# Softmax denominator accumulation in the attention block: separate rotating accumulator, new slots for the sums and their evacuation

A Trainium2 kernel in raw Bass, reviewed for correctness before it was run.

## The reference

~~~python
import numpy as np
import jax
import jax.numpy as jnp
def _softmax(x, axis=-1):
    return jax.nn.softmax(x, axis=axis)
def _gelu(x):
    return jax.nn.gelu(x, approximate=True)
def _silu(x):
    return jax.nn.silu(x)
def _sigmoid(x):
    return jax.nn.sigmoid(x)
def _layernorm(x, axis=-1, eps=1e-05):
    m = jnp.mean(x, axis=axis, keepdims=True)
    v = jnp.var(x, axis=axis, keepdims=True)
    return (x - m) / jnp.sqrt(v + eps)
def _scatter_add(tgt, idx, src, axis=0):
    return tgt.at[idx].add(src)
def _segment_sum(src, seg, n):
    return jax.ops.segment_sum(src, seg, n)
kernel_name = 'mk_seq_preln_d1_jaxref_r2_464dff'
def setup_inputs(seed: int=0):
    np.random.seed(seed)
    _w = jnp.asarray
    def _L0_attn_setup():
        import jax, jax.numpy as jnp
        import numpy as np
        NUM_HEAD = 16
        D_Q = 256
        D_KV = 256
        ROPE_BASE = 10000.0
        def _cos_sin(seq_len, dim):
            pos = jnp.arange(seq_len, dtype=jnp.float32)[:, None]
            ids = jnp.arange(dim // 2, dtype=jnp.float32)
            theta = ROPE_BASE ** (-2.0 * ids) / (dim // 2)
            r = pos * theta[None, :]
            return (jnp.cos(r), jnp.sin(r))
        def _rope(x, cos, sin):
            b, s, d = x.shape
            xv = x.reshape(b, s, d // 2, 2)
            x0, x1 = (xv[..., 0], xv[..., 1])
            out = jnp.stack([x0 * cos - x1 * sin, x1 * cos + x0 * sin], axis=-1)
            return out.reshape(b, s, d)
        key = jax.random.key(seed)
        ks = jax.random.split(key, 10)
        d_model, d_q, d_kv = (512, D_Q, D_KV)
        b, s = (2, 1024)
        w = lambda k, i, o: jax.random.normal(k, (i, o), dtype=jnp.float32) * 0.02
        return {'x': jax.random.normal(ks[0], (b, s, d_model), dtype=jnp.float32), 'Wd_q_w': w(ks[1], d_model, d_q), 'Wd_q_b': jnp.zeros((d_q,), jnp.float32), 'Wu_q_w': w(ks[2], d_q, d_model), 'Wu_q_b': jnp.zeros((d_model,), jnp.float32), 'Wq_r_w': w(ks[3], d_q, d_model), 'Wq_r_b': jnp.zeros((d_model,), jnp.float32), 'Wk_r_w': w(ks[4], d_model, d_model), 'Wk_r_b': jnp.zeros((d_model,), jnp.float32), 'Wd_kv_w': w(ks[5], d_model, d_kv), 'Wd_kv_b': jnp.zeros((d_kv,), jnp.float32), 'Wu_k_w': w(ks[6], d_kv, d_model), 'Wu_k_b': jnp.zeros((d_model,), jnp.float32), 'Wu_v_w': w(ks[7], d_kv, d_model), 'Wu_v_b': jnp.zeros((d_model,), jnp.float32), 'Wo_w': w(ks[8], d_model, d_model), 'Wo_b': jnp.zeros((d_model,), jnp.float32)}
    _L0_attn_in = _L0_attn_setup()
    def _L0_ffn_setup():
        import jax, jax.numpy as jnp
        import numpy as np
        DIM = 512
        def _reference_tuple_inner(x, W_r, W_k, W_v, mu_r, mu_k):
            B, T, C = x.shape
            x_prev = jnp.concatenate([jnp.zeros((B, 1, C), x.dtype), x[:, :-1, :]], axis=1)
            xr = mu_r * x + (1.0 - mu_r) * x_prev
            xk = mu_k * x + (1.0 - mu_k) * x_prev
            r = jax.nn.sigmoid(jnp.einsum('btc,dc->btd', xr, W_r))
            k = jnp.einsum('btc,dc->btd', xk, W_k)
            k_act = jnp.square(jax.nn.relu(k))
            out = r * jnp.einsum('btc,dc->btd', k_act, W_v)
            new_state = x[:, -1, :]
            return (out, new_state)
        key = jax.random.key(seed)
        ks = jax.random.split(key, 6)
        B, T, C = (8, 1024, DIM)
        x = jax.random.normal(ks[0], (B, T, C), dtype=jnp.float32)
        s = 1.0 / np.sqrt(C)
        W_r = jax.random.uniform(ks[1], (C, C), jnp.float32, -s, s)
        W_k = jax.random.uniform(ks[2], (C, C), jnp.float32, -s, s)
        W_v = jax.random.uniform(ks[3], (C, C), jnp.float32, -s, s)
        mu_r = jax.random.uniform(ks[4], (C,), jnp.float32)
        mu_k = jax.random.uniform(ks[5], (C,), jnp.float32)
        return {'x': x, 'W_r': W_r, 'W_k': W_k, 'W_v': W_v, 'mu_r': mu_r, 'mu_k': mu_k}
    _L0_ffn_in = _L0_ffn_setup()
    _d = {'L0_attn_x': _L0_attn_in['x'], 'L0_attn_Wd_q_w': _L0_attn_in['Wd_q_w'], 'L0_attn_Wd_q_b': _L0_attn_in['Wd_q_b'], 'L0_attn_Wu_q_w': _L0_attn_in['Wu_q_w'], 'L0_attn_Wu_q_b': _L0_attn_in['Wu_q_b'], 'L0_attn_Wq_r_w': _L0_attn_in['Wq_r_w'], 'L0_attn_Wq_r_b': _L0_attn_in['Wq_r_b'], 'L0_attn_Wk_r_w': _L0_attn_in['Wk_r_w'], 'L0_attn_Wk_r_b': _L0_attn_in['Wk_r_b'], 'L0_attn_Wd_kv_w': _L0_attn_in['Wd_kv_w'], 'L0_attn_Wd_kv_b': _L0_attn_in['Wd_kv_b'], 'L0_attn_Wu_k_w': _L0_attn_in['Wu_k_w'], 'L0_attn_Wu_k_b': _L0_attn_in['Wu_k_b'], 'L0_attn_Wu_v_w': _L0_attn_in['Wu_v_w'], 'L0_attn_Wu_v_b': _L0_attn_in['Wu_v_b'], 'L0_attn_Wo_w': _L0_attn_in['Wo_w'], 'L0_attn_Wo_b': _L0_attn_in['Wo_b'], 'L0_ffn_W_r': _L0_ffn_in['W_r'], 'L0_ffn_W_k': _L0_ffn_in['W_k'], 'L0_ffn_W_v': _L0_ffn_in['W_v'], 'L0_ffn_mu_r': _L0_ffn_in['mu_r'], 'L0_ffn_mu_k': _L0_ffn_in['mu_k']}
    _x0 = _d['L0_attn_x']
    _d['L0_attn_x'] = jax.random.normal(jax.random.fold_in(jax.random.key(seed), 1), (8, 1024, 512), dtype=_x0.dtype)
    del _x0
    return _d
def reference(L0_attn_x, L0_attn_Wd_q_w, L0_attn_Wd_q_b, L0_attn_Wu_q_w, L0_attn_Wu_q_b, L0_attn_Wq_r_w, L0_attn_Wq_r_b, L0_attn_Wk_r_w, L0_attn_Wk_r_b, L0_attn_Wd_kv_w, L0_attn_Wd_kv_b, L0_attn_Wu_k_w, L0_attn_Wu_k_b, L0_attn_Wu_v_w, L0_attn_Wu_v_b, L0_attn_Wo_w, L0_attn_Wo_b, L0_ffn_W_r, L0_ffn_W_k, L0_ffn_W_v, L0_ffn_mu_r, L0_ffn_mu_k):
    def _L0_attn_ref(x, Wd_q_w, Wd_q_b, Wu_q_w, Wu_q_b, Wq_r_w, Wq_r_b, Wk_r_w, Wk_r_b, Wd_kv_w, Wd_kv_b, Wu_k_w, Wu_k_b, Wu_v_w, Wu_v_b, Wo_w, Wo_b):
        import jax, jax.numpy as jnp
        import numpy as np
        NUM_HEAD = 16
        D_Q = 256
        D_KV = 256
        ROPE_BASE = 10000.0
        def _cos_sin(seq_len, dim):
            pos = jnp.arange(seq_len, dtype=jnp.float32)[:, None]
            ids = jnp.arange(dim // 2, dtype=jnp.float32)
            theta = ROPE_BASE ** (-2.0 * ids) / (dim // 2)
            r = pos * theta[None, :]
            return (jnp.cos(r), jnp.sin(r))
        def _rope(x, cos, sin):
            b, s, d = x.shape
            xv = x.reshape(b, s, d // 2, 2)
            x0, x1 = (xv[..., 0], xv[..., 1])
            out = jnp.stack([x0 * cos - x1 * sin, x1 * cos + x0 * sin], axis=-1)
            return out.reshape(b, s, d)
        b, s, d_model = x.shape
        h = NUM_HEAD
        hd = d_model // h
        scale = jnp.sqrt(jnp.float32(h + D_KV + D_Q))
        def heads(t):
            return t.reshape(b, s, h, hd).transpose(0, 2, 1, 3)
        cos, sin = _cos_sin(s, d_model)
        ct_q = x @ Wd_q_w + Wd_q_b
        qt_c = heads(ct_q @ Wu_q_w + Wu_q_b)
        qt_r = heads(_rope(ct_q @ Wq_r_w + Wq_r_b, cos, sin))
        query = qt_c + qt_r
        ct_kv = x @ Wd_kv_w + Wd_kv_b
        kt_c = heads(ct_kv @ Wu_k_w + Wu_k_b)
        kt_r = heads(_rope(x @ Wk_r_w + Wk_r_b, cos, sin))
        key = kt_c + kt_r
        value = heads(ct_kv @ Wu_v_w + Wu_v_b)
        attn = jnp.einsum('bhqd,bhkd->bhqk', query, key) / scale
        attn = jax.nn.softmax(attn, axis=-1)
        out = jnp.einsum('bhqk,bhkd->bhqd', attn, value)
        out = out.transpose(0, 2, 1, 3).reshape(b, s, d_model)
        return out @ Wo_w + Wo_b
    def _L0_ffn_ref(x, W_r, W_k, W_v, mu_r, mu_k):
        import jax, jax.numpy as jnp
        import numpy as np
        DIM = 512
        def _reference_tuple_inner(x, W_r, W_k, W_v, mu_r, mu_k):
            B, T, C = x.shape
            x_prev = jnp.concatenate([jnp.zeros((B, 1, C), x.dtype), x[:, :-1, :]], axis=1)
            xr = mu_r * x + (1.0 - mu_r) * x_prev
            xk = mu_k * x + (1.0 - mu_k) * x_prev
            r = jax.nn.sigmoid(jnp.einsum('btc,dc->btd', xr, W_r))
            k = jnp.einsum('btc,dc->btd', xk, W_k)
            k_act = jnp.square(jax.nn.relu(k))
            out = r * jnp.einsum('btc,dc->btd', k_act, W_v)
            new_state = x[:, -1, :]
            return (out, new_state)
        return _reference_tuple_inner(x, W_r, W_k, W_v, mu_r, mu_k)[0]
    x = L0_attn_x
    x = x + _L0_attn_ref(_layernorm(x, axis=-1), L0_attn_Wd_q_w, L0_attn_Wd_q_b, L0_attn_Wu_q_w, L0_attn_Wu_q_b, L0_attn_Wq_r_w, L0_attn_Wq_r_b, L0_attn_Wk_r_w, L0_attn_Wk_r_b, L0_attn_Wd_kv_w, L0_attn_Wd_kv_b, L0_attn_Wu_k_w, L0_attn_Wu_k_b, L0_attn_Wu_v_w, L0_attn_Wu_v_b, L0_attn_Wo_w, L0_attn_Wo_b)
    x = x + _L0_ffn_ref(_layernorm(x, axis=-1), L0_ffn_W_r, L0_ffn_W_k, L0_ffn_W_v, L0_ffn_mu_r, L0_ffn_mu_k)
    return x
_drawn_inputs = setup_inputs
def setup_inputs(seed=0):
    import zlib
    import numpy as np
    out = dict(_drawn_inputs(seed))
    spreads = {'L0_attn_Wd_q_b': (0.0, 0.8),
     'L0_attn_Wu_q_b': (0.0, 0.8),
     'L0_attn_Wq_r_b': (0.0, 0.8),
     'L0_attn_Wk_r_b': (0.0, 2.0),
     'L0_attn_Wd_kv_b': (0.0, 0.519),
     'L0_attn_Wu_k_b': (0.0, 2.0),
     'L0_attn_Wu_v_b': (0.0, 0.396),
     'L0_attn_Wo_b': (0.0, 0.1)}
    factors = {'L0_attn_Wd_q_w': 8.0,
     'L0_attn_Wu_q_w': 8.0,
     'L0_attn_Wq_r_w': 8.0,
     'L0_attn_Wk_r_w': 8.0,
     'L0_attn_Wd_kv_w': 8.0,
     'L0_attn_Wu_k_w': 8.0,
     'L0_attn_Wu_v_w': 3.708,
     'L0_ffn_W_r': 3.147,
     'L0_ffn_mu_r': 6.487}
    for name, (base, spread) in spreads.items():
        noise = np.random.default_rng([zlib.crc32(name.encode()), seed]).standard_normal(out[name].shape)
        drawn = base * np.exp(spread * noise) if base else spread * noise
        out[name] = jnp.asarray(drawn.astype(out[name].dtype))
    for name, factor in factors.items():
        out[name] = (out[name] * factor).astype(out[name].dtype)
    return out
~~~

## The kernel before

This version passed the check below.

Parts that the change does not touch are left out, as marked.

~~~python
import itertools
from contextlib import ExitStack
import concourse.bass as bass
from concourse import mybir
F32 = mybir.dt.float32
F32R = mybir.dt.float32r
ALU = mybir.AluOpType
ACT = mybir.ActivationFunctionType
AX = mybir.AxisListType.X
B, S, D, H = 8, 1024, 512, 16
DL = 256
HD = D // H
P = 128
FC = D // P
LC = DL // P
HG = P // HD
NG = B * FC
CH = 512
TPC = CH // P
CPB = S // CH
KT = S // P
EPS = 1e-5
SCALE = float(H + DL + DL) ** -0.5
SWAP = [i ^ 1 for i in range(32)]
def is_first(c):
    return type(c) is int and c == 0
def fold_block(nc, sem, t, w, att, drams, load_x):
    (wdq_d, wdkv_d, wuq_d, wqr_d, wuk_d, wuv_d, wkr_d, bdq_d, bdkv_d, buq_d, bqr_d, buk_d, bkr_d, buv_d,
     cos_d, sin_d, ident_d) = drams
    with ExitStack() as ctx:
        def sb(name, shape, dt=F32):
            return ctx.enter_context(nc.sbuf_tensor(name, shape, dt))
# ... lines 33 to 48 left out
        ps_a = [ctx.enter_context(nc.psum_tensor(f"fold_a{i}", [P, D], F32)) for i in range(2)]
        ps_y = [ctx.enter_context(nc.psum_tensor(f"fold_y{i}", [P, D], F32)) for i in range(2)]
        ps_b = ctx.enter_context(nc.psum_tensor("fold_bias", [P, D], F32))
        ps_v = ctx.enter_context(nc.psum_tensor("fold_vbias", [P, D], F32))
# ... lines 53 to 70 left out
        FIRST = 3
        n_loads = [16 * FIRST, 16 * (len(loads) - FIRST)]
        @block.sync
        def _(sp):
            for n, (dst, src) in enumerate(loads):
                sp.dma_start(dst[:], src).then_inc(loaded[0 if n < FIRST else 1], 16)
            load_x(sp)
        @block.tensor
# ... lines 79 to 127 left out
        def _(dve):
            nc.vector.memset(att["k"][0][ROWS:ROWS + 1, :, :].bitcast(F32), 1.0)
            nc.vector.memset(att["ones"][:], 1.0).then_inc(att["ones_done"], 1)
            for part in ("rot_hi", "rot_lo"):
                nc.vector.memset(w[part][:, :, 2 * HD:P].bitcast(F32), 0.0)
            nc.vector.memset(bd_cols[:], 1.0).then_inc(bias_sb, 1)
            for i in range(3 * FC):
# ... lines 135 to 148 left out
                elif kind == 1:
                    kf = k_full[:, c % 2, :]
                    nc.vector.tensor_copy(kf[:, 0:HD], a[:, 0:HD])
                    nc.vector.tensor_tensor(kf[:, HD:D], a[:, HD:D], wkr[:, c, HD:D], ALU.add).then_inc(k_sum, 1)
                    dve.wait_ge(k_sum, c + 1)
                    dve.wait_ge(hi_done, i + 1)
# ... lines 155 to 164 left out
            nc.vector.tensor_tensor(t["bk"][:, :], ps_b[:, 2 * FC:3 * FC], buk[:, :], ALU.add)
            nc.vector.tensor_tensor(t["bv"][:, :], ps_v[:, :], buv[:, :], ALU.add).then_inc(bias_sb, 1)
            dve.wait_ge(bias_sb, 2)
            for total, rot, row in ((t["bq"], rot_q, 0), (t["bk"], rot_k, HD)):
# ... lines 169 to 173 left out
NQ = S // CH
QT = CH // P
ROWS = 3 * HD
MR = 4
HALF_TILES = HG * QT
KCS = S // CH
def tiles(half, first, last):
    return [(half, j, kc) for j in range(first, last) for kc in range(KCS)]
USE = tiles(0, 0, HALF_TILES) + tiles(1, 0, 1) + [(0, HALF_TILES, 0)] + tiles(1, 1, HALF_TILES) + [(1, HALF_TILES, 0)]
USES = len(USE)
STEPS = USES
ROWS_AT = [USE.index((half, HALF_TILES, 0)) for half in range(2)]
BANK = [sum(j < HALF_TILES for _, j, _ in USE[:u]) % MR for u in range(USES)]
EARLIER = [max(v for v in range(-USES, u) if BANK[v] == BANK[u]) for u in range(USES)]
LOADS = 3 * NQ + 3
# ... lines 189 to 202 left out
def max_product(nc, pe, att, banks, ident, m, r, loads, u):
# ... lines 204 to 207 left out
    if j == HALF_TILES:
        pe.wait_ge(att["m_rows"], m * 2 + half + 1)
        nc.tensor.transpose(bank[0:HALF_TILES, 0:P], att["row_max"][:, half, :], ident[:]).then_inc(att["m_scored"], 1)
        return
    if u == 0:
        pe.wait_ge(att["loaded"][r], 16 * LOADS * loads)
    h, q = divmod(j, QT)
    nc.tensor.matmul(bank[:, :], att["q"][r][0:ROWS, half, h, q * P:(q + 1) * P],
                     att["k"][r][0:ROWS, h, kc * CH:(kc + 1) * CH], start=True, stop=True).then_inc(att["m_scored"], 1)
def max_reduce(nc, dve, att, banks, m, u):
    half, j, kc = USE[u]
# ... lines 219 to 236 left out
def project_block(nc, sem, held, t, w, x_v, x_in, x_loaded, att, grouped, scratch):
    qh_d, ql_d, kh_d, kl_d, v_d = scratch
    ITEMS = [("q", 1), ("q", 2), ("q", 3), ("k", 1), ("k", 2), ("k", 3), ("q", 0), ("k", 0)] + [("v", s) for s in range(TPC)]
    NI = len(ITEMS)
    STORED = 2 * FC
    PLAIN = STORED - 2
    RING = 4
    TR = 2
    TURNS = {3: (0, 1), 5: (2, 3)}
    AFTER = [2] * 7 + [3] * 5
    ENDS = list(itertools.accumulate(FC - 1 + a for a in AFTER))
    assert ENDS[-1] == STEPS - 1
    with ExitStack() as ctx:
        def sb(name, shape, dt=F32):
            return ctx.enter_context(nc.sbuf_tensor(name, shape, dt))
# ... lines 252 to 265 left out
        turned = ctx.enter_context(nc.psum_tensor("ps_turned", [P, TR, CH], F32))
        rotated_too = ctx.enter_context(nc.psum_tensor("ps_rotated", [P, 2, CH], F32))
# ... lines 268 to 270 left out
        ps_p = [ctx.enter_context(nc.psum_tensor(f"ps_p{i}", [P, CH], F32)) for i in range(RING)]
# ... lines 272 to 336 left out
        def _(pe):
# ... lines 338 to 360 left out
            def item(c, par, n, between):
# ... lines 362 to 365 left out
                elif n < RING + PLAIN:
                    pe.wait_ge(lo_done, c * STORED + n - RING + 1)
                else:
                    pe.wait_ge(g0_done, c * 2 + n - RING - PLAIN + 1)
                out = ps_p[n % RING][:, :]
                if kind == "v":
                    hi, lo, ts_ = xT_hi[par], xT_lo[par], slice(g * P, (g + 1) * P)
                    for f in range(FC):
                        nc.tensor.matmul(out, hi[:, f, ts_], w["v_hi"][:, f, :], start=f == 0, stop=False)
                        nc.tensor.matmul(out, hi[:, f, ts_], w["v_lo"][:, f, :], start=False, stop=False)
                        m = nc.tensor.matmul(out, lo[:, f, ts_], w["v_hi"][:, f, :], start=False, stop=f == FC - 1)
                        if f < FC - 1:
                            between()
                else:
                    m = features(out, par, kind, slice(g * P, (g + 1) * P), between)
                m.then_inc(proj, 1)
            def body(i, last):
                for par in range(CPB):
                    c = i * CPB + par
                    pe.wait_ge(xlo_done, c * FC + FC)
                    final = last and par == CPB - 1
                    todo = list(range(STEPS - 1)) if final else []
                    def maxima(count):
                        for _ in range(count if todo else 0):
                            max_product(nc, pe, att, ps_m, t["ident"], 0, 0, 1, todo.pop(0))
                    rotated(c, par, lambda: None)
# ... lines 392 to 402 left out
            with pe.Fori(1, last_i) as i:
                body(i, False)
            body(last_i, True)
            max_product(nc, pe, att, ps_m, t["ident"], 0, 0, 1, STEPS - 1)
        @block.scalar
        def _(act):
            def x_hi(c, par, f):
                act.wait_ge(transposed, c * FC + f + 1)
                if f == 0 and not (type(c) is int and c < CPB):
                    act.wait_ge(proj, (c - CPB) * NI + NI)
                nc.scalar.copy(xT_hi[par][:, f, :], ps_t[f % TR][:, :]).then_inc(xhi_done, 1)
# ... lines 414 to 418 left out
            def high(c, n):
                kind, g = ITEMS[n]
                act.wait_ge(proj, c * NI + n + 1)
                if n >= RING or not is_first(c):
                    act.wait_ge(stored[n % RING], 32 * (c * (STORED // RING) + n // RING))
                bias = t["bq"] if kind == "q" else t["bk"]
                nc.scalar.activation(st_hi[:, n % RING, :], ps_p[n % RING][:, :], ACT.Identity,
                                     bias=bias[:, g:g + 1]).then_inc(hi_done, 1)
            def body(i, last):
                for par in range(CPB):
                    c = i * CPB + par
                    rot(c)
                    for n in range(PLAIN):
                        high(c, n)
                        if not (last and par == CPB - 1):
                            for f in TURNS.get(n, ()):
                                x_hi(c + 1, 1 - par, f)
# ... lines 436 to 443 left out
            with act.Fori(1, last_i) as i:
                body(i, False)
            body(last_i, True)
        @block.gpsimd
        def _(pool):
            nc.gpsimd.memset(minus_half[:], -0.5).then_inc(half_set, 1)
            pool.wait_ge(half_set, 1)
            def inv_std(c):
                pool.wait_ge(ln_step, c * 3 + 3)
                nc.gpsimd.tensor_tensor(rstd[:, :], rstd[:, :], minus_half[:, :], ALU.pow).then_inc(rstd_done, 1)
            nc.gpsimd.memset(y_sum[:], 0.0).then_inc(rot_zero, 1)
            pool.wait_ge(rot_zero, 1)
            def body(i, last):
                for par in range(CPB):
                    c = i * CPB + par
                    cs = slice(par * CH, (par + 1) * CH)
                    pool.wait_ge(rot_swap, c + 1)
                    nc.gpsimd.tensor_tensor(y_cos[:, :], y_rot[:, :], t["cos"][:, cs], ALU.mult)
                    nc.gpsimd.tensor_tensor(y_swap[:, :], y_swap[:, :], t["sin"][:, cs], ALU.mult).then_inc(rot_mul, 1)
                    pool.wait_ge(rot_mul, c + 1)
                    if not is_first(c):
                        pool.wait_ge(g0_done, c * 2)
                    for k in range(2):
                        rows = slice(k * HD, (k + 1) * HD)
                        p_ = nc.gpsimd.tensor_tensor(y_sum[0:HD, k, :], y_cos[rows, :], y_swap[rows, :], ALU.add)
                        p_.then_inc(rot_sum, 1)
                        pool.wait_ge(rot_sum, c * 2 + k + 1)
                    if not (last and par == CPB - 1):
                        inv_std(c + 1)
            inv_std(0)
            body(0, False)
            with pool.Fori(1, last_i) as i:
                body(i, False)
            body(last_i, True)
        @block.vector
        def _(dve):
            def norm(c, par, loads):
# ... lines 481 to 490 left out
                dve.wait_ge(ln_step, c * 3 + 2)
                nc.vector.tensor_scalar(rstd[:, :], mv[:, :, 1], EPS, None, ALU.add).then_inc(ln_step, 1)
                dve.wait_ge(rstd_done, c + 1)
                for s in range(TPC):
# ... lines 495 to 501 left out
            def low(c, n):
                kind, g = ITEMS[n]
                bias = t["bq"] if kind == "q" else t["bk"]
                dve.wait_ge(hi_done, c * STORED + n + 1)
                nc.vector.scalar_tensor_tensor(st_lo[:, n % RING, :], ps_p[n % RING][:, :], bias[:, g:g + 1],
                                               st_hi[:, n % RING, :], ALU.add, ALU.subtract).then_inc(lo_done, 1)
            def group0_sum(c, k):
                n = PLAIN + k
                bias = t["bq"] if k == 0 else t["bk"]
                dve.wait_ge(proj, c * NI + n + 1)
                dve.wait_ge(rot_sum, c * 2 + k + 1)
                if not is_first(c):
                    dve.wait_ge(lo_done, (c - 1) * STORED + n + 1)
                nc.vector.scalar_tensor_tensor(g0[:, k, :], ps_p[n % RING][:, :], bias[:, 0:1],
                                               y_sum[:, k, :], ALU.add, ALU.add).then_inc(g0_done, 1)
            def group0_low(c, k):
                n = PLAIN + k
# ... lines 519 to 521 left out
            def v_tile(c, s):
# ... lines 523 to 526 left out
                nc.vector.tensor_tensor(st_v[:, s, :], ps_p[n % RING][:, :], t["bv"][:, :],
                                        ALU.add).then_inc(v_done, 1)
            def after(c, n):
                if n < PLAIN:
                    low(c, n)
                elif n < STORED:
                    group0_sum(c, n - PLAIN)
                else:
                    if n == STORED:
                        group0_low(c, 0)
                        group0_low(c, 1)
                    v_tile(c, n - STORED)
            def body(i, last):
                for par in range(CPB):
                    c = i * CPB + par
                    more = not (last and par == CPB - 1)
                    dve.wait_ge(rot_y, c + 1)
                    if not is_first(c):
                        dve.wait_ge(rot_sum, c * 2)
                    dve.sem_inc(held, 1)
                    nc.vector.stream_shuffle(y_swap[:, :], y_rot[:, :], SWAP).then_inc(rot_swap, 1)
                    if more:
                        norm(c + 1, 1 - par, i + 1 + par)
                    if last and par == CPB - 1:
                        for n in range(NI):
                            begun = ENDS[n - 1] if n else 0
                            uses = range(begun, ENDS[n])
                            max_reduce(nc, dve, att, ps_m, 0, uses[0])
                            if n >= 1:
                                after(c, n - 1)
                            for u in uses[1:]:
                                max_reduce(nc, dve, att, ps_m, 0, u)
                        after(c, NI - 1)
                        max_reduce(nc, dve, att, ps_m, 0, USES - 1)
                        return
                    for n in range(NI):
                        after(c, n)
                        for f in TURNS.get(n, ()):
                            x_lo(c + 1, 1 - par, f)
            norm(0, 0, 1)
            for f in range(FC):
                x_lo(0, 0, f)
            body(0, False)
            with dve.Fori(1, last_i) as i:
                body(i, False)
            body(last_i, True)
def attend_block(nc, sem, held, t, att, scratch, o_d, l_d):
    KB = 2
    ROUNDS = KT // KB
    UNITS = NQ * ROUNDS
    UT = KB * HG
    TILES = UNITS * UT
    SR = 3
    PR = 3
    ADDS = ROUNDS + 1
    SUMMED = [3]
    SUMS = len(SUMMED)
    RUN = TILES + NQ
    L_AT = 3 * UT
    HALF_RUN = ROUNDS * UT + 1
    assert RUN % SR == 0 and R3 * UNITS % PR == 0
    def is_last(n):
        return type(n) is int and n == NG - 1
    def place(e):
        return e + (e >= L_AT) + (e >= L_AT + ROUNDS * UT)
    def l_place(n, qc):
        return RUN if is_last(n) and qc == NQ - 1 else L_AT + (qc + 1) * HALF_RUN
    def taken(n, v):
        if is_first(n):
            return v + (v < L_AT)
        return n * RUN + v
    with ExitStack() as ctx:
        def sb(name, shape, dt=F32):
            return ctx.enter_context(nc.sbuf_tensor(name, shape, dt))
        for r in range(1, R3):
            group_buffers(att, sb, r)
        qs, ks, vt, ones = att["q"], att["k"], att["v"], att["ones"]
        loaded, v_loaded, m_scored, m_read, m_stacked = (att[k] for k in ("loaded", "v_loaded", "m_scored", "m_read", "m_stacked"))
        probs = sb("probs", [P, PR, KB, HG, CH])
        pairs = sb("pairs", [P, ROUNDS, HG, CH])
        o_sb = sb("o_sb", [P, NQ, CH])
        l_sb = sb("l_sb", [P, NQ, CH])
        ps_s = [ctx.enter_context(nc.psum_tensor(f"ps_s{i}", [P, CH], F32)) for i in range(SR)]
        ps_m = [ctx.enter_context(nc.psum_tensor(f"ps_m{i}", [P, CH], F32)) for i in range(MR)]
        ps_o = ctx.enter_context(nc.psum_tensor("ps_o", [P, CH], F32))
        rows_set = sem("rows_set")
        scored = sem("scored")
        exped = sem("exped")
        pv_done = sem("pv_done")
        pair_done = sem("pair_done")
        joined = sem("joined")
        sum_done = sem("sum_done")
        o_out = sem("o_out")
        o_stored = [sem(f"o_stored{q}") for q in range(NQ)]
        l_stored = [sem(f"l_stored{q}") for q in range(NQ)]
        block = ctx.enter_context(nc.Block())
        def rounds(step):
            for n in range(NG):
                step(n // R3, n % R3, n)
        @block.sync
        def _(sp):
            def store_o(n, qc):
                sp.wait_ge(o_out, n * NQ + qc + 1)
                sp.sem_inc(held, 1)
                sp.dma_start(o_d[n, :, qc * CH:(qc + 1) * CH], o_sb[:, qc, :]).then_inc(o_stored[qc], 16)
            def store_l(n, qc):
                sp.wait_ge(exped, taken(n, l_place(n, qc)))
                sp.sem_inc(held, 1)
                sp.dma_start(l_d[n, :, qc * CH:(qc + 1) * CH], l_sb[0:P - HD + 1:HD, qc, :]).then_inc(l_stored[qc], 16)
            def step(i, r, n):
                if not (type(n) is int and n + 2 >= NG):
                    if not is_first(n):
                        sp.wait_ge(pv_done, n * UNITS)
                        sp.sem_inc(held, 1)
                    load_group(sp, att, scratch, n + 2, (r + 2) % R3)
                if not is_first(n):
                    store_o(n - 1, 1)
                    store_l(n - 1, 1)
                if not is_last(n):
                    stack_max(sp, held, att, n + 1, (r + 1) % R3, 0)
                store_o(n, 0)
                store_l(n, 0)
                if not is_last(n):
                    stack_max(sp, held, att, n + 1, (r + 1) % R3, 1)
            load_group(sp, att, scratch, 1, 1)
# ... lines 652 to 659 left out
        SPREAD = [[1] * UT + [0] for _ in range(UNITS)]
        SPREAD[ROUNDS][2] = 2
        SPREAD[UNITS - 1][UT] = 1
        SPREAD_FIRST = [[0] * (UT + 1) if u < 2 else [2, 1, 1, 2, 1, 1, 2, 1, 0] for u in range(UNITS)]
        SPREAD_FIRST[UNITS - 1][UT] = 1
        SPREAD_FIRST[2][1] = 0
        assert sum(map(sum, SPREAD)) == sum(map(sum, SPREAD_FIRST)) == STEPS
        @block.tensor
        def _(pe):
            def scores(n, r, u, x):
                qc, w = divmod(u, ROUNDS)
                a, kt = x % HG, w * KB + x // HG
                v = place(u * UT + x)
                if u == 0 and x == 0 and type(n) is int and n == 1:
                    pe.wait_ge(rows_set, 16 * (R3 - 1))
                if w == 0 and x == 0:
                    pe.wait_ge(m_stacked[qc], 16 * (n + 1))
                if v >= SR or not is_first(n):
                    pe.wait_ge(exped, taken(n, v - SR))
                nc.tensor.matmul(ps_s[v % SR][:, :], ks[r][:, a, kt * P:(kt + 1) * P],
                                 qs[r][:, qc, a, :], start=True, stop=True).then_inc(scored, 1)
            def pv(n, i, r, u):
                qc, w = divmod(u, ROUNDS)
                if u == 0:
                    pe.wait_ge(v_loaded[r], 16 * (i + 1))
                if w == 0 and not (is_first(n) and qc == 0):
                    pe.wait_ge(o_out, n * NQ + qc)
                pe.wait_ge(exped, taken(n, place(u * UT + UT - 1)))
                for k in range(KB):
                    kt = w * KB + k
                    for a in range(HG):
                        m = nc.tensor.matmul(ps_o[a * HD:(a + 1) * HD, :], vt[r][:, kt, a * HD:(a + 1) * HD],
                                             probs[:, (r * UNITS + u) % PR, k, a, :], start=kt == 0, stop=kt == KT - 1)
                m.then_inc(pv_done, 1)
            def sums(n, qc):
                v = l_place(n, qc)
                pe.wait_ge(exped, taken(n, v - SR))
                for k, w in enumerate(SUMMED):
                    pe.wait_ge(joined, 32 * (n * NQ + qc + 1))
                    for a in range(HG):
                        m = nc.tensor.matmul(ps_s[v % SR][a * HD:(a + 1) * HD, :], ones[:, :], pairs[:, w, a, :],
                                             start=k == 0, stop=k == SUMS - 1)
                    m.then_inc(sum_done, 1)
            def step(i, r, n):
                r1 = (r + 1) % R3
                i1 = i + 1 if r1 == 0 else i
                todo = [] if is_last(n) else list(range(STEPS))
                spread = SPREAD_FIRST if is_first(n) else SPREAD
                def maxima(count):
                    for _ in range(count if todo else 0):
                        max_product(nc, pe, att, ps_m, t["ident"], n + 1, r1, i1 + 1, todo.pop(0))
                for u in range(UNITS):
                    for x in range(UT):
                        maxima(spread[u][x])
                        scores(n, r, u, x)
                    if u >= 1:
                        pv(n, i, r, u - 1)
                        if u == ROUNDS + 2:
                            sums(n, 0)
                        if u == 2 and not is_first(n):
                            sums(n - 1, 1)
                    elif not is_first(n):
                        pv(n - 1, i if r else i - 1, (r - 1) % R3, UNITS - 1)
                    maxima(spread[u][UT])
                if is_last(n):
                    pv(n, i, r, UNITS - 1)
                    sums(n, 1)
            pe.wait_ge(att["ones_done"], 1)
            rounds(step)
        @block.scalar
        def _(act):
            def take_o(n, qc):
                act.wait_ge(pv_done, n * UNITS + (qc + 1) * ROUNDS)
                if not is_first(n):
                    act.wait_ge(o_stored[qc], 16 * n)
                nc.scalar.copy(o_sb[:, qc, :], ps_o[:, :]).then_inc(o_out, 1)
            def take_l(n, qc):
                v = l_place(n, qc)
                act.wait_ge(sum_done, (n * NQ + qc + 1) * SUMS)
                if not is_first(n):
                    act.wait_ge(l_stored[qc], 16 * n)
                nc.scalar.copy(l_sb[:, qc, :], ps_s[v % SR][:, :]).then_inc(exped, 1)
            def step(i, r, n):
                for u in range(UNITS):
                    if u == ROUNDS + 1:
                        take_o(n, 0)
                    if u == ROUNDS + 3:
                        take_l(n, 0)
                    if u == 1 and not is_first(n):
                        take_o(n - 1, 1)
                    if u == 3 and not is_first(n):
                        take_l(n - 1, 1)
                    if u >= PR or not is_first(n):
                        act.wait_ge(pv_done, n * UNITS + u - PR + 1)
                        qc, w = divmod(u - PR, ROUNDS)
                        act.wait_ge(pair_done, (n * NQ + qc) * ADDS + w + 1)
                    for x in range(UT):
                        act.wait_ge(scored, n * TILES + u * UT + x + 1)
                        nc.scalar.activation(probs[:, (r * UNITS + u) % PR, x // HG, x % HG, :], ps_s[place(u * UT + x) % SR][:, :],
                                             ACT.Exp, scale=SCALE).then_inc(exped, 1)
                if is_last(n):
                    take_o(n, 1)
                    take_l(n, 1)
            rounds(step)
        @block.gpsimd
        def _(pool):
            def step(i, r, n):
                for u in range(UNITS):
                    qc, w = divmod(u, ROUNDS)
                    h = n * NQ + qc
                    if not (is_first(n) and qc == 0):
                        if w == 0:
                            pool.wait_ge(joined, 32 * h - 16)
                        elif w == 1:
                            pool.wait_ge(joined, 32 * h)
                        elif w == 2:
                            pool.wait_ge(pair_done, h * ADDS)
                        else:
                            pool.wait_ge(sum_done, h * SUMS)
                    pool.wait_ge(exped, taken(n, place(u * UT + UT - 1)))
                    nc.gpsimd.tensor_tensor(pairs[:, w, :, :], probs[:, (r * UNITS + u) % PR, 0, :, :], probs[:, (r * UNITS + u) % PR, 1, :, :],
                                            ALU.add).then_inc(pair_done, 1)
                    if w == 1:
                        pool.wait_ge(pair_done, h * ADDS + 2)
                        nc.gpsimd.dma_start(pairs[:, 1, :, :], pairs[:, 0, :, :], accum_op=ALU.add).then_inc(joined, 16)
                    if w == 3:
                        pool.wait_ge(pair_done, h * ADDS + 4)
                        nc.gpsimd.tensor_tensor(pairs[:, 3, :, :], pairs[:, 2, :, :], pairs[:, 3, :, :],
                                                ALU.add).then_inc(pair_done, 1)
                        pool.wait_ge(pair_done, h * ADDS + 5)
                        pool.wait_ge(joined, 32 * h + 16)
                        nc.gpsimd.dma_start(pairs[:, 3, :, :], pairs[:, 1, :, :], accum_op=ALU.add).then_inc(joined, 16)
            rounds(step)
        @block.vector
        def _(dve):
            def step(i, r, n):
                if not is_last(n):
                    for u in range(USES):
                        max_reduce(nc, dve, att, ps_m, n + 1, u)
            rounds(step)
def mix_block(nc, sem, held, t, x_d, o_d, l_d, inv_d, wo_d, wr_d, wk_d, wv_d, bo_d, mur_d, muk_d, out_d):
    RELU = 2
    with ExitStack() as ctx:
        def sb(name, shape, dt=F32):
            return ctx.enter_context(nc.sbuf_tensor(name, shape, dt))
        w_hi = {k: sb(f"mix_w_{k}_hi", [P, FC, D], F32R) for k in "okrv"}
        w_lo = {k: sb(f"mix_w_{k}_lo", [P, FC, D], F32R) for k in "okrv"}
        bo = sb("bo", [P, D])
        mu_r = sb("mu_r", [P, FC])
        mu_k = sb("mu_k", [P, FC])
        x_in = sb("mix_x_in", [P, TPC, D])
        xs = [sb(f"xs{i}", [P, TPC, D]) for i in range(2)]
        o_in = sb("o_in", [P, FC, CH])
        o_hi = sb("o_hi", [P, FC, CH], F32R)
        o_lo = sb("o_lo", [P, FC, CH], F32R)
        xT = [sb(f"xT{i}", [P, FC, CH + 1]) for i in range(2)]
        diff = sb("diff", [P, FC, CH])
        mixed = sb("mixed", [P, FC, CH])
        xn = mixed[:].rearrange("p f t -> p (f t)").rearrange("p (s d) -> p s d", s=TPC)
        xk_hi = sb("xk_hi", [P, FC, CH], F32R)
        xk_lo = sb("xk_lo", [P, FC, CH], F32R)
        xr_hi = sb("xr_hi", [P, FC, CH], F32R)
        xr_lo = sb("xr_lo", [P, FC, CH], F32R)
        relu = sb("relu", [P, RELU, CH])
        ka_hi = sb("ka_hi", [P, FC, CH], F32R)
        ka_lo = sb("ka_lo", [P, FC, CH], F32R)
        gate = sb("gate", [P, TPC, D])
        stats = sb("mix_stats", [P, TPC, 6])
# ... lines 828 to 830 left out
        ps_t = [ctx.enter_context(nc.psum_tensor(f"mix_t{i}", [P, CH], F32)) for i in range(FC)]
        ps_p = [ctx.enter_context(nc.psum_tensor(f"mix_p{i}", [P, CH], F32)) for i in range(TPC)]
# ... lines 833 to 878 left out
        ORDER = "okrv"
        staging = {"o": x_in, "k": xs[1], "r": diff, "v": mixed}
        SC = H * S // P
        sums = gate[:].rearrange("p s d -> p (s d)")[:, 0:B * SC].rearrange("p (b c) -> p b c", b=B)
        inv = relu[:].rearrange("p r t -> p (r t)")[:, 0:B * SC].rearrange("p (b c) -> p b c", b=B)
        def by_batch(a):
            return a.rearrange("(b h) t -> b (h t)", b=B).rearrange("b (p c) -> p b c", p=P)
        inv_v = inv_d.rearrange("(b g a) t -> b g a t", g=FC, a=HG)
        last_i = B - 1
        def chunks(eng, body):
            body(0, False)
            with eng.Fori(1, last_i) as i:
                body(i, False)
            body(last_i, True)
        @block.sync
        def _(sp):
            def load_o(b, par, o_too=True):
                cs = slice(par * CH, (par + 1) * CH)
                if o_too:
                    sp.dma_start(o_in[:], o_v[b, :, :, cs]).then_inc(o_loaded, 16)
                for a in range(HG):
                    sp.dma_start(o_lo[a * HD:(a + 1) * HD, :, :].bitcast(F32),
                                 inv_v[b, :, a, cs].rearrange("(o g) t -> o g t", o=1).broadcast_to([HD, FC, CH])
# ... lines 902 to 937 left out
            sp.wait_ge(out_stored, 16 * B * CPB)
        @block.tensor
        def _(pe):
            def product(out, stat_hi, stat_lo, mov_hi, mov_lo):
                for f in range(FC):
                    nc.tensor.matmul(out, stat_hi(f), mov_hi(f), start=f == 0, stop=False)
                    nc.tensor.matmul(out, stat_hi(f), mov_lo(f), start=False, stop=False)
                    m = nc.tensor.matmul(out, stat_lo(f), mov_hi(f), start=False, stop=f == FC - 1)
                return m
            def by_token(s, hi, lo, k):
# ... lines 948 to 956 left out
            def transposes(c):
                pe.wait_ge(normed, c + 1)
                for f in range(FC):
                    if not is_first(c):
                        pe.wait_ge(xT_done, (c - 1) * FC + f + 1)
                    for s in range(TPC):
                        m = nc.tensor.transpose(ps_t[f][:, s * P:(s + 1) * P], xn[:, s, f * P:(f + 1) * P], t["ident"][:])
                    m.then_inc(transposed, 1)
            def body(i, last):
                for par in range(CPB):
                    c = i * CPB + par
                    more = not (last and par == CPB - 1)
                    if more:
                        project(c + 1)
                    pe.wait_ge(xkl_done, c + 1)
                    for g in range(FC):
                        if more:
                            pe.wait_ge(x1_done, (c + 1) * TPC + g + 1)
                        else:
                            pe.wait_ge(gated, (c - 1) * TPC + g + 1)
                        gs = slice(g * P, (g + 1) * P)
# ... lines 978 to 991 left out
            transposes(0)
            pe.wait_ge(w_split_lo, len(ORDER))
            chunks(pe, body)
        @block.scalar
# ... lines 996 to 1058 left out
        def _(pool):
            nc.gpsimd.memset(xT[0][:, :, 0:1], 0.0).then_inc(zero_done, 1)
            nc.gpsimd.memset(minus_half[:], -0.5).then_inc(half_set, 1)
            pool.wait_ge(half_set, 1)
            pool.wait_ge(small_loaded, 16 * 3)
            def inv_std(c):
                pool.wait_ge(ln_step, c * 3 + 3)
                nc.gpsimd.tensor_tensor(rstd[:, :], rstd[:, :], minus_half[:, :], ALU.pow).then_inc(rstd_done, 1)
            def divide(c):
                pool.wait_ge(o_loaded, 16 * (c + 1))
                pool.wait_ge(inv_loaded, 16 * HG * (c + 1))
                nc.gpsimd.tensor_tensor(o_in[:], o_in[:], o_lo[:].bitcast(F32), ALU.mult).then_inc(o_div, 1)
            def o_low(c):
                pool.wait_ge(oh_done, c + 1)
                nc.gpsimd.tensor_tensor(o_lo[:], o_in[:], o_hi[:], ALU.subtract).then_inc(ol_done, 1)
            def add_bias(c, par, s):
                if s == 0:
                    pool.wait_ge(x_loaded, 16 * (c + 1))
                nc.gpsimd.tensor_tensor(xs[par][:, s, :], x_in[:, s, :], bo[:, :], ALU.add).then_inc(xb_done, 1)
            def edge(c):
                pool.wait_ge(xT_done, c * FC + FC)
                if not is_first(c):
                    pool.wait_ge(xr_done, c)
                pool.sem_inc(held, 1)
                nc.gpsimd.tensor_copy(xT[1][:, :, 0:1], xT[0][:, :, CH:CH + 1]).then_inc(edge_done, 1)
            def body(i, last):
                for par in range(CPB):
# ... lines 1086 to 1102 left out
                    for s in range(TPC):
                        pool.wait_ge(gated, c * TPC + s + 1)
                        nc.gpsimd.tensor_tensor(gate[:, s, :], gate[:, s, :], xs[par][:, s, :], ALU.add).then_inc(out_done, 1)
                        if two_more:
                            pool.wait_ge(out_done, c * TPC + s + 1)
# ... lines 1108 to 1118 left out
        def _(dve):
# ... lines 1120 to 1123 left out
            def norm(c, par):
                x = xs[par]
                for s in range(TPC):
                    dve.wait_ge(xb_done, c * TPC + s + 1)
                    dve.wait_ge(wo_done, c * TPC + s + 1)
                    nc.vector.tensor_tensor(x[:, s, :], ps_p[s][:, :], x[:, s, :], ALU.add).then_inc(x1_done, 1)
                for s in range(TPC):
                    dve.wait_ge(x1_done, c * TPC + s + 1)
# ... lines 1132 to 1138 left out
                dve.wait_ge(ln_step, c * 3 + 2)
                nc.vector.tensor_scalar(rstd[:, :], mv[:, :, 1], EPS, None, ALU.add).then_inc(ln_step, 1)
                dve.wait_ge(rstd_done, c + 1)
                if not is_first(c):
# ... lines 1143 to 1198 left out
            dve.wait_ge(o_loaded, 16)
            dve.wait_ge(inv_loaded, 16 * HG)
            nc.vector.tensor_tensor(o_in[:], o_in[:], o_lo[:].bitcast(F32), ALU.mult).then_inc(o_div, 1)
            dve.wait_ge(oh_done, 1)
# ... lines 1203 to 1212 left out
def block_program(nc, x, wdqT, bdq, wuq, buq, wqr, bqr, wkr, bkr, wdkvT, bdkv, wuk, buk, wuv, buv, wo, bo,
                  wrT, wkT, wvT, mu_r, mu_k, cos, sin, ident, out):
    def scratch(name, shape, dt):
        return nc.dram_tensor(name, shape, dt, kind="Internal").ap()
# ... lines 1217 to 1221 left out
    with ExitStack() as ctx:
        def sem(name):
            return ctx.enter_context(nc.semaphore(name))
        held = sem("held")
        t = {"ident": ctx.enter_context(nc.sbuf_tensor("ident", [P, P], F32))}
        kept = ExitStack()
        def keep(name, shape, dt=F32):
            return kept.enter_context(nc.sbuf_tensor(name, shape, dt))
# ... lines 1230 to 1245 left out
        with ExitStack() as early:
            def sb(name, shape, dt=F32):
                return early.enter_context(nc.sbuf_tensor(name, shape, dt))
# ... lines 1249 to 1268 left out
def kernel(**inputs):
# ... lines 1270 to 1286 left out
    cos, sin = (np.ascontiguousarray(np.tile(a, (2, 1))) for a in (cos, sin))
# ... lines 1288 to 1299 left out
    args = [nc.dram_tensor(f"in_{k}", v.shape, mybir.dt.from_np(v.dtype), kind="ExternalInput").ap()
            for k, v in arrays.items()]
    out = nc.dram_tensor("out", (B, S, D), F32, kind="ExternalOutput").ap()
# ... lines 1303 to 1306 left out
~~~

## The change

The probabilities' row sums move from the last `pairs` slot into a two-slot accumulator `full`, indexed by half-group `h % FULL`, so one half's sum can be multiplied out while the next is collected. At w==1 the accumulating DMA is replaced by a GpSimd add, and the old w==3 add into the accumulator by an accumulating DMA at w==2. The last pair's DMA is deferred until after the next half's first add, so GpSimd does not stall on it. The PE sums and ScalarE evacuations move later in the schedule, with `L_AT` shifted to match.

~~~diff
--- before.py
+++ after.py
@@ -578,12 +578,12 @@
     TILES = UNITS * UT
     SR = 3
     PR = 3
     ADDS = ROUNDS + 1
-    SUMMED = [3]
-    SUMS = len(SUMMED)
+    SUMS = 1
+    FULL = 2
     RUN = TILES + NQ
-    L_AT = 3 * UT
+    L_AT = 4 * UT
     HALF_RUN = ROUNDS * UT + 1
     assert RUN % SR == 0 and R3 * UNITS % PR == 0
     def is_last(n):
         return type(n) is int and n == NG - 1
@@ -602,9 +602,10 @@
             group_buffers(att, sb, r)
         qs, ks, vt, ones = att["q"], att["k"], att["v"], att["ones"]
         loaded, v_loaded, m_scored, m_read, m_stacked = (att[k] for k in ("loaded", "v_loaded", "m_scored", "m_read", "m_stacked"))
         probs = sb("probs", [P, PR, KB, HG, CH])
-        pairs = sb("pairs", [P, ROUNDS, HG, CH])
+        pairs = sb("pairs", [P, ROUNDS - 1, HG, CH])
+        full = sb("full", [P, FULL, HG, CH])
         o_sb = sb("o_sb", [P, NQ, CH])
         l_sb = sb("l_sb", [P, NQ, CH])
         ps_s = [ctx.enter_context(nc.psum_tensor(f"ps_s{i}", [P, CH], F32)) for i in range(SR)]
         ps_m = [ctx.enter_context(nc.psum_tensor(f"ps_m{i}", [P, CH], F32)) for i in range(MR)]
@@ -693,14 +694,13 @@
                 m.then_inc(pv_done, 1)
             def sums(n, qc):
                 v = l_place(n, qc)
                 pe.wait_ge(exped, taken(n, v - SR))
-                for k, w in enumerate(SUMMED):
-                    pe.wait_ge(joined, 32 * (n * NQ + qc + 1))
-                    for a in range(HG):
-                        m = nc.tensor.matmul(ps_s[v % SR][a * HD:(a + 1) * HD, :], ones[:, :], pairs[:, w, a, :],
-                                             start=k == 0, stop=k == SUMS - 1)
-                    m.then_inc(sum_done, 1)
+                pe.wait_ge(joined, 32 * (n * NQ + qc + 1))
+                for a in range(HG):
+                    m = nc.tensor.matmul(ps_s[v % SR][a * HD:(a + 1) * HD, :], ones[:, :], full[:, (n * NQ + qc) % FULL, a, :],
+                                         start=True, stop=True)
+                m.then_inc(sum_done, 1)
             def step(i, r, n):
                 r1 = (r + 1) % R3
                 i1 = i + 1 if r1 == 0 else i
                 todo = [] if is_last(n) else list(range(STEPS))
@@ -713,11 +713,11 @@
                         maxima(spread[u][x])
                         scores(n, r, u, x)
                     if u >= 1:
                         pv(n, i, r, u - 1)
-                        if u == ROUNDS + 2:
+                        if u == ROUNDS + 3:
                             sums(n, 0)
-                        if u == 2 and not is_first(n):
+                        if u == 3 and not is_first(n):
                             sums(n - 1, 1)
                     elif not is_first(n):
                         pv(n - 1, i if r else i - 1, (r - 1) % R3, UNITS - 1)
                     maxima(spread[u][UT])
@@ -742,54 +742,61 @@
             def step(i, r, n):
                 for u in range(UNITS):
                     if u == ROUNDS + 1:
                         take_o(n, 0)
-                    if u == ROUNDS + 3:
-                        take_l(n, 0)
+                    if u == ROUNDS and not is_first(n):
+                        take_l(n - 1, 1)
                     if u == 1 and not is_first(n):
                         take_o(n - 1, 1)
-                    if u == 3 and not is_first(n):
-                        take_l(n - 1, 1)
+                    if u == 0 and not is_first(n):
+                        take_l(n - 1, 0)
                     if u >= PR or not is_first(n):
                         act.wait_ge(pv_done, n * UNITS + u - PR + 1)
                         qc, w = divmod(u - PR, ROUNDS)
-                        act.wait_ge(pair_done, (n * NQ + qc) * ADDS + w + 1)
+                        act.wait_ge(pair_done, (n * NQ + qc) * ADDS + [1, 2, 4, 5][w])
                     for x in range(UT):
                         act.wait_ge(scored, n * TILES + u * UT + x + 1)
                         nc.scalar.activation(probs[:, (r * UNITS + u) % PR, x // HG, x % HG, :], ps_s[place(u * UT + x) % SR][:, :],
                                              ACT.Exp, scale=SCALE).then_inc(exped, 1)
                 if is_last(n):
+                    take_l(n, 0)
                     take_o(n, 1)
                     take_l(n, 1)
             rounds(step)
         @block.gpsimd
         def _(pool):
+            def add_last_pair(h):
+                pool.wait_ge(pair_done, h * ADDS + 5)
+                pool.wait_ge(joined, 32 * h + 16)
+                nc.gpsimd.dma_start(full[:, h % FULL, :, :], pairs[:, 2, :, :], accum_op=ALU.add).then_inc(joined, 16)
             def step(i, r, n):
                 for u in range(UNITS):
                     qc, w = divmod(u, ROUNDS)
                     h = n * NQ + qc
-                    if not (is_first(n) and qc == 0):
+                    acc = full[:, h % FULL, :, :]
+                    into = [pairs[:, 0, :, :], acc, pairs[:, 1, :, :], pairs[:, 2, :, :]][w]
+                    if h >= 1:
                         if w == 0:
+                            pool.wait_ge(pair_done, h * ADDS)
+                        elif w == 1 and h >= FULL:
+                            pool.wait_ge(sum_done, h - FULL + 1)
+                        elif w == 2:
                             pool.wait_ge(joined, 32 * h - 16)
-                        elif w == 1:
+                        elif w == 3:
                             pool.wait_ge(joined, 32 * h)
-                        elif w == 2:
-                            pool.wait_ge(pair_done, h * ADDS)
-                        else:
-                            pool.wait_ge(sum_done, h * SUMS)
                     pool.wait_ge(exped, taken(n, place(u * UT + UT - 1)))
-                    nc.gpsimd.tensor_tensor(pairs[:, w, :, :], probs[:, (r * UNITS + u) % PR, 0, :, :], probs[:, (r * UNITS + u) % PR, 1, :, :],
+                    nc.gpsimd.tensor_tensor(into, probs[:, (r * UNITS + u) % PR, 0, :, :], probs[:, (r * UNITS + u) % PR, 1, :, :],
                                             ALU.add).then_inc(pair_done, 1)
+                    if w == 0 and h >= 1:
+                        add_last_pair(h - 1)
                     if w == 1:
                         pool.wait_ge(pair_done, h * ADDS + 2)
-                        nc.gpsimd.dma_start(pairs[:, 1, :, :], pairs[:, 0, :, :], accum_op=ALU.add).then_inc(joined, 16)
-                    if w == 3:
+                        nc.gpsimd.tensor_tensor(acc, pairs[:, 0, :, :], acc, ALU.add).then_inc(pair_done, 1)
+                    if w == 2:
                         pool.wait_ge(pair_done, h * ADDS + 4)
-                        nc.gpsimd.tensor_tensor(pairs[:, 3, :, :], pairs[:, 2, :, :], pairs[:, 3, :, :],
-                                                ALU.add).then_inc(pair_done, 1)
-                        pool.wait_ge(pair_done, h * ADDS + 5)
-                        pool.wait_ge(joined, 32 * h + 16)
-                        nc.gpsimd.dma_start(pairs[:, 3, :, :], pairs[:, 1, :, :], accum_op=ALU.add).then_inc(joined, 16)
+                        nc.gpsimd.dma_start(acc, pairs[:, 1, :, :], accum_op=ALU.add).then_inc(joined, 16)
+                if is_last(n):
+                    add_last_pair(n * NQ + NQ - 1)
             rounds(step)
         @block.vector
         def _(dve):
             def step(i, r, n):
~~~

## The check

The check is the build for the chip, then a run in the instruction-level simulator with its race detector on. The run must end, and the outputs must be finite and agree with the reference within bounds. The ways it can end:

A. it passes
B. a data race: two accesses to the same memory (SBUF, PSUM or DRAM) that nothing orders, a PSUM bank conflict among them
C. a semaphore race: a wait that different increments can meet, or an increment or clear that is not ordered with a wait and can change what the wait sees
D. deadlock or hang: instructions wait on each other for ever, whether the build finds the cycle, the simulator stops, or the run times out
E. NaN or inf turns up in an output or on the way
F. wrong values: finite, but they differ from the reference by more than the check allows
G. a read of memory that was never written or still holds another tile's data, or an access out of bounds
H. the build refuses the kernel: no space, an operand or instruction that the hardware rules do not allow, or a check of the builder such as low-precision accumulation
I. the chip stops the program with an error

## The review, before the run

Constants: UNITS=8, UT=8, ADDS=5, RUN=66, SR=3, and `h = n*NQ + qc`.

**Score-bank positions, safe.** With `L_AT=32`, tiles take positions 0..31 and 33..64. The sum for qc=0 takes 65, and the sum for qc=1 takes 98, which is position 32 of the next run. ScalarE follows that order: `take_l(n - 1, 0)` precedes unit 0 and `take_l(n - 1, 1)` precedes unit 4. Run 0 yields 64+1 increments, so position 0 of run 1 is increment 66, matching `n * RUN + v`. PE issues `sums(n, 0)` after position 64 and `sums(n-1, 1)` after position 31. Bank 2 is taken after positions 62 and 29 are evacuated. The tail positions 65 and 66 also agree.

**`pair_done`, safe.** Each h gives w0=1, w1=2, accumulator add=3, w2=4, w3=5. ScalarE's `[1, 2, 4, 5][w]` names the right reader of each `probs` slot. All increments come from GpSimd in program order.

**`full` reuse, nominally safe.** The write at w==1 waits `sum_done >= h - 1`, which is the PE read of half h-2. That read sits at PE unit 7 of the previous step or unit 3 of this one, so no cycle forms.

**SP order, safe.** `store_l(n, 0)` now waits for ScalarE's next step, unit 0. `stack_max(n+1, ..., 1)` follows it and is needed only at unit 4 of that step. `l_sb` is still guarded by `l_stored[qc]`.

**Space.** `pairs` plus `full` is 40 KiB per partition, up from 32. Visible buffers come to about 204 KiB (`probs` 48, three groups near 108, `o_sb` and `l_sb` 8, the 40). That is tight but should fit in roughly 208.

**`joined`, the least trusted place.** Two accumulating DMAs per half raise it by 16 each. Call them M(h), issued at w==2 from `pairs[:, 1]`, and L(h), issued by `add_last_pair(h)` after the next half's w==0 add. The intended levels are 32h+16 after M(h) and 32h+32 after L(h).

L(h) waits `joined >= 32 * h + 16` before issue. Everything issued by then totals exactly that, so this wait is sound.

M(h) waits only `pool.wait_ge(joined, 32 * h - 16)`. `add_last_pair(h - 1)` has already waited for that same value on the same engine, so the line adds nothing. L(h-1) can still be in flight when M(h) is issued.

With h=1:
- M(0) brings `joined` to 16.
- L(0) is issued at unit 4 and M(1) at unit 6, with no completion wait on L(0) between.
- PE's `sums(0, 0)` waits for 32, meaning L(0), but 16 from M(1), or a mixture, also gives 32.
- GpSimd's w==3 wait `pool.wait_ge(joined, 32 * h)` also asks for 32 before overwriting `pairs[:, 2]`, the source of L(0). It too can be met by M(1).

No indirect edge rescues it. M(h) also waits on `exped` for its unit, but ScalarE's waits are on `scored`, `pv_done`, `pair_done`, `o_stored`, `l_stored` and sums older than h-1, and none of them leads to L(h-1). The only outside consumer of L(h-1) is `sums` for h-1, at PE unit 3 or 7, after the scores that release M(h).

Sharing the GpSimd queue does not help. The Trainium skill's DMA page says that DMAs on one queue are not ordered in completion, and that a threshold on a semaphore shared by two in-flight DMAs can be met early by the later one's engine completions. The old code waited `joined >= 32 * h` at w==1, before the next half's first DMA, so only one was ever in flight.

Simulated timing may well finish L(h-1) first, since two units of exponentials separate the issues. Values would then be right, but the ordering is unproved and a race detector should object. The consequent data conflicts are PE reading `full` and GpSimd overwriting `pairs[:, 2]` under L(h-1).

**Numerics and initialisation, safe.** The same eight tiles are summed in fp32. Each accumulator is first written by the w==1 pair add, then added in place behind `pair_done`.

Chances: A 14%, B 9%, C 68%, D 2%, E 1%, F 1%, G 1%, H 3%, I 1%.

Forecast: C.

## The result

The version failed with a semaphore race.

~~~text
SemaphoreRace: Pool (I-20287) increments semaphore 155:joined from 32 to 48 and is not ordered after PE (I-4475)'s wait for it >= 32, which can be met by Pool (I-20278) (incremented it to 32) and also by this update: on hardware the wait may pass after either.
~~~

## The repair

A later version passed the same check. Against the failing version:

~~~diff
--- before.py
+++ after.py
@@ -610,18 +610,19 @@
         ps_s = [ctx.enter_context(nc.psum_tensor(f"ps_s{i}", [P, CH], F32)) for i in range(SR)]
         ps_m = [ctx.enter_context(nc.psum_tensor(f"ps_m{i}", [P, CH], F32)) for i in range(MR)]
         ps_o = ctx.enter_context(nc.psum_tensor("ps_o", [P, CH], F32))
         rows_set = sem("rows_set")
         scored = sem("scored")
         exped = sem("exped")
         pv_done = sem("pv_done")
         pair_done = sem("pair_done")
         joined = sem("joined")
+        filled = sem("filled")
         sum_done = sem("sum_done")
         o_out = sem("o_out")
         o_stored = [sem(f"o_stored{q}") for q in range(NQ)]
         l_stored = [sem(f"l_stored{q}") for q in range(NQ)]
         block = ctx.enter_context(nc.Block())
         def rounds(step):
             for n in range(NG):
                 step(n // R3, n % R3, n)
         @block.sync
@@ -689,19 +690,19 @@
                 for k in range(KB):
                     kt = w * KB + k
                     for a in range(HG):
                         m = nc.tensor.matmul(ps_o[a * HD:(a + 1) * HD, :], vt[r][:, kt, a * HD:(a + 1) * HD],
                                              probs[:, (r * UNITS + u) % PR, k, a, :], start=kt == 0, stop=kt == KT - 1)
                 m.then_inc(pv_done, 1)
             def sums(n, qc):
                 v = l_place(n, qc)
                 pe.wait_ge(exped, taken(n, v - SR))
-                pe.wait_ge(joined, 32 * (n * NQ + qc + 1))
+                pe.wait_ge(filled, 16 * (n * NQ + qc + 1))
                 for a in range(HG):
                     m = nc.tensor.matmul(ps_s[v % SR][a * HD:(a + 1) * HD, :], ones[:, :], full[:, (n * NQ + qc) % FULL, a, :],
                                          start=True, stop=True)
                 m.then_inc(sum_done, 1)
             def step(i, r, n):
                 r1 = (r + 1) % R3
                 i1 = i + 1 if r1 == 0 else i
                 todo = [] if is_last(n) else list(range(STEPS))
                 spread = SPREAD_FIRST if is_first(n) else SPREAD
@@ -760,35 +761,35 @@
                 if is_last(n):
                     take_l(n, 0)
                     take_o(n, 1)
                     take_l(n, 1)
             rounds(step)
         @block.gpsimd
         def _(pool):
             def add_last_pair(h):
                 pool.wait_ge(pair_done, h * ADDS + 5)
-                pool.wait_ge(joined, 32 * h + 16)
-                nc.gpsimd.dma_start(full[:, h % FULL, :, :], pairs[:, 2, :, :], accum_op=ALU.add).then_inc(joined, 16)
+                pool.wait_ge(joined, 16 * h + 16)
+                nc.gpsimd.dma_start(full[:, h % FULL, :, :], pairs[:, 2, :, :], accum_op=ALU.add).then_inc(filled, 16)
             def step(i, r, n):
                 for u in range(UNITS):
                     qc, w = divmod(u, ROUNDS)
                     h = n * NQ + qc
                     acc = full[:, h % FULL, :, :]
                     into = [pairs[:, 0, :, :], acc, pairs[:, 1, :, :], pairs[:, 2, :, :]][w]
                     if h >= 1:
                         if w == 0:
                             pool.wait_ge(pair_done, h * ADDS)
                         elif w == 1 and h >= FULL:
                             pool.wait_ge(sum_done, h - FULL + 1)
                         elif w == 2:
-                            pool.wait_ge(joined, 32 * h - 16)
+                            pool.wait_ge(joined, 16 * h)
                         elif w == 3:
-                            pool.wait_ge(joined, 32 * h)
+                            pool.wait_ge(filled, 16 * h)
                     pool.wait_ge(exped, taken(n, place(u * UT + UT - 1)))
                     nc.gpsimd.tensor_tensor(into, probs[:, (r * UNITS + u) % PR, 0, :, :], probs[:, (r * UNITS + u) % PR, 1, :, :],
                                             ALU.add).then_inc(pair_done, 1)
                     if w == 0 and h >= 1:
                         add_last_pair(h - 1)
                     if w == 1:
                         pool.wait_ge(pair_done, h * ADDS + 2)
                         nc.gpsimd.tensor_tensor(acc, pairs[:, 0, :, :], acc, ALU.add).then_inc(pair_done, 1)
                     if w == 2:
~~~

## Which parts matter

Each of these was run through the same check:

- only the part of the repair at lines 619 to 619 (from `sum_done = sem("sum_done")`) of the failing version: failed with a semaphore race, as before
- the repair without its part at lines 698 to 698 (from `pe.wait_ge(joined, 32 * (n * NQ + qc + 1))`) of the failing version: deadlocked ("DeadlockException: Deadlock detected! / simulate(): machine quiescent with 27 timeline(s) still parked — deadlock: /   core 0 I-15494: parked on SemWait { wait: SyncWait { sync_type: semaphore, id: 157, ant_name: Some("sum_done"), wait_mode: sem_ge_imm, wait_value: Some(2), wait_reg: None }, receive_overhead_ns: 8 }")
- the repair without its part at lines 769 to 770 (from `pool.wait_ge(joined, 32 * h + 16)`) of the failing version: deadlocked ("DeadlockException: Deadlock detected! / simulate(): machine quiescent with 22 timeline(s) still parked — deadlock: /   core 0 I-15418: parked on SemWait { wait: SyncWait { sync_type: semaphore, id: 157, ant_name: Some("sum_done"), wait_mode: sem_ge_imm, wait_value: Some(1), wait_reg: None }, receive_overhead_ns: 8 }")
- the repair without its part at lines 783 to 785 (from `pool.wait_ge(joined, 32 * h - 16)`) of the failing version: deadlocked ("DeadlockException: Deadlock detected! / simulate(): machine quiescent with 35 timeline(s) still parked — deadlock: /   core 0 I-15518: parked on SemWait { wait: SyncWait { sync_type: semaphore, id: 154, ant_name: Some("pair_done"), wait_mode: sem_ge_imm, wait_value: Some(14), wait_reg: None }, receive_overhead_ns: 4 }")

## Why

**The fault.** Two accumulating DMAs per half raise one semaphore, `joined`, and the change lets the second DMA of one half be in flight together with the first DMA of the next half. Call them M(h), issued from `pairs[:, 1]` at w==2, and L(h), issued by `add_last_pair(h)` after the w==0 add of half h+1. PE's wait before reading `full` is `pe.wait_ge(joined, 32 * (n * NQ + qc + 1))`. For half 0 that is 32.

GpSimd issues M(0), then L(0) at unit 4, then M(1) at unit 6. The only `joined` wait between L(0) and M(1) is `pool.wait_ge(joined, 32 * h - 16)`. It asks for 16 at h=1, which L(0) had already waited for, so L(0) need not have completed when M(1) is issued. The `exped` and `pair_done` waits there do not depend on L(0) either. PE's `sums(0, 0)` comes after the scores of unit 7, while M(1) needs only the exponentials of unit 6.

In the simulated order M(0) gives 16, L(0) gives 32 and M(1) gives 48. PE's wait for 32 is meant for L(0), yet M(1)'s increment could meet it too. That is the message.

The numbers agree. From L(0) to M(1) the code issues these:
- at w==1: a wait, an add, a wait, an add;
- at w==2: two waits, an add, a wait, then the DMA.

M(1) is therefore nine instructions after L(0), and I-20287 is nine after I-20278. Threshold 32 on PE belongs to half 0 alone.

The previous version also shared `joined`. Its w==1 wait for `32 * h`, placed before the next half's first DMA, kept a single DMA in flight.

**The repair.** M keeps `joined` and L gets `filled`. PE waits on `filled`, which M cannot raise. L(h) follows the w==3 wait `pool.wait_ge(filled, 16 * h)`, so L(h-1) is complete first. M(h) follows L(h-1)'s wait for `joined >= 16 * h`, so M(h-1) is complete first. Each semaphore then has at most one DMA outstanding. This is a cure: PE's read and the reuse of `pairs[:, 2]` now depend on the right DMA.

**The part runs.** The declaration alone changes nothing. The other parts must go together, because M and L now count on separate semaphores, each of which rises 16 per half.

- *Without line 698:* PE's `sums(0, 1)` in step 1 unit 3 waits for `joined >= 64`, which needs M(3), due on GpSimd at unit 6. ScalarE's `take_l(0, 1)` stands before unit 4's exponentials and waits for `sum_done >= 2`. GpSimd needs those exponentials first, and `joined` stays at 48.
- *Without 769 to 770:* nothing raises `filled`. PE stops at `sums(0, 0)`, and ScalarE at `take_l(0, 0)` waits for `sum_done >= 1`.
- *Without 783 to 785:* at half 2, GpSimd's w==2 wait asks for 48 before M(2), when M(0) and M(1) give only 32. ScalarE's wait for `pair_done >= 14` is half 2's w==2 add, which stands behind that wait.

In the repaired code the w==2 wait repeats what `add_last_pair(h - 1)` already awaited. It only has to be no higher.

A smaller repair would be `32 * h` in the failing version's w==2 wait, at the cost of an earlier GpSimd stall (not run).

The moved sums, `L_AT`, the `pair_done` counts and the two slots of `full` are not themselves at fault; the repair keeps them. The evidence does not settle whether values were wrong in the failing run, where L(0) landed first.

## On a chip

It could do harm: the Trainium skill's page "DMA: Bandwidth & Descriptors" says that when two DMAs in flight share one semaphore, the later one's early engine completions can satisfy the wait for the earlier one. PE would then read `full` before the last pair was added and produce wrong softmax denominators, and GpSimd could overwrite `pairs[:, 2]` under the DMA that reads it. M(1) is issued two units after L(0), so how often that would happen is not shown.

## The review in hindsight

The review forecast C, and the tool reported C. The deciding step was to compare w==2's threshold with what GpSimd had already awaited: "`add_last_pair(h - 1)` has already waited for that same value on the same engine, so the line adds nothing." It then put h=1 into numbers and named the semaphore, PE's wait for 32 and M(1) as the increment that could meet it, all as in the message.

It also followed the `exped` path and found that PE's `sums` stands after the scores that release M(h), which closed the indirect ordering. Its guess that the simulator would land L(h-1) first fits the values 32 and then 48. The data conflicts it expected on `full` and `pairs[:, 2]` were not reported; the message shown names the semaphore race alone. No real flaw shows in the argument.

## What to carry to other kernels

When a change lets the wait for a DMA's completion fall after the next DMA's issue, count how many DMAs can be outstanding on each semaphore and ask which increments can meet each threshold. A wait placed before a new issue adds no order if the same engine has already waited for that value on a semaphore that is not lowered in between. Where a wait is meant for one of several DMAs that may be in flight together, give each its own semaphore, one per in-flight slot and not one per stream, or wait for the earlier DMA's full count before issuing the next, and rescale every threshold together: three runs with one part of the repair left out deadlocked.
